# A change to a kernel

A Trainium2 kernel in raw Bass. Each change is traced through the code before it is run; then its result is given, and at the end why.

## The inputs

From the reference program:

~~~python
kernel_name = 'mk_lm_tower_d2_tok_ids256_r4_019969'
~~~

The reference program's inputs, by name, type and shape:

~~~text
x: int32 [64, 256]
L0_tok_emb_2: float32 [125000, 64]
L0_tok_emb_3: float32 [125000, 64]
L0_tok_emb_4: float32 [125000, 64]
L0_attn_kw1: float32 [64, 64]
L0_attn_kb1: float32 [64]
L0_attn_kw2: float32 [32, 64]
L0_attn_kb2: float32 [32]
L0_attn_qw1: float32 [64, 64]
L0_attn_qb1: float32 [64]
L0_attn_qw2: float32 [32, 64]
L0_attn_qb2: float32 [32]
L0_attn_vw: float32 [64, 64]
L0_attn_vb: float32 [64]
L0_ffn_W_gat: float32 [64, 16]
L0_ffn_att_src: float32 [4, 4]
L0_ffn_att_dst: float32 [4, 4]
L0_ffn_b_gat: float32 [16]
L0_ffn_ln_gamma: float32 [16]
L0_ffn_ln_beta: float32 [16]
L0_ffn_W1: float32 [4, 64, 128]
L0_ffn_b1: float32 [4, 128]
L0_ffn_W2: float32 [4, 128, 64]
L0_ffn_b2: float32 [4, 64]
L0_ffn_edge_index: int32 [2, 262144]
L1_attn_W_qkv: float32 [192, 64]
L1_attn_b_qkv: float32 [192]
L1_attn_kln_w: float32 [16, 1, 4]
L1_attn_kln_b: float32 [16, 1, 4]
L1_attn_vln_w: float32 [16, 1, 4]
L1_attn_vln_b: float32 [16, 1, 4]
L1_attn_W_proj: float32 [64, 64]
L1_attn_b_proj: float32 [64]
L1_ffn_attention_mask: float32 [8, 1, 1, 1024]
L1_ffn_wr: float32 [64, 1]
L1_ffn_br: float32 [1]
L1_ffn_w1: float32 [64, 256]
L1_ffn_b1: float32 [256]
L1_ffn_w2: float32 [256, 64]
L1_ffn_b2: float32 [64]
~~~

## The kernel

This version passes the check below. Parts that the changes do not touch are left out, as marked.

~~~python
from contextlib import ExitStack
import concourse.bass as bass
from concourse import mybir
ALU = mybir.AluOpType
ACT = mybir.ActivationFunctionType
AX = mybir.AxisListType
F32 = mybir.dt.float32
BF16 = mybir.dt.bfloat16
F32R = mybir.dt.float32r
I32 = mybir.dt.int32
I16 = mybir.dt.int16
U32 = mybir.dt.uint32
P = 128
B, T, D = 64, 256, 64
M = B * T
TILES = M // P
# ... lines 17 to 19 left out
ST = 4
SB = ST // 2
# ... lines 22 to 27 left out
EDGES = 262144
COLS = EDGES // P
NODE_COLS = M // P
ALL_COLS = COLS + NODE_COLS
# ... lines 32 to 34 left out
ROW = 24
# ... lines 36 to 38 left out
KEEP = T // 2 - 1
# ... lines 40 to 45 left out
CONST, CONST_N = columns([
    ("ident", 128), ("causal", 384), ("fold", 1), ("sin_scale", 1),
    ("sin_bias", 1), ("eps", 1), ("iota", 128), ("bit_sign", 7), ("before", 128), ("embed", 512),
    ("own_head", 128), ("zero", 1), ("flip", 7), ("all_but_last", 128), ("slice_at", 1), ("twice", 1), ("ones", 1), ("ones_row", 128),
# ... lines 50 to 59 left out
class Chain:
    def __init__(self, eng, sem):
        self.eng, self.sem, self.n = eng, sem, 0
    def step(self, ins):
        ins.then_inc(self.sem, 1)
        self.n += 1
    def settle(self):
        self.eng.wait_ge(self.sem, self.n)
def spread(ap, n):
    return ap.unsqueeze(len(ap.shape)).broadcast_to(list(ap.shape) + [n])
def repeat(ap, n):
    s = list(ap.shape)
# ... lines 72 to 78 left out
def exact_rows(do, v, to, row, part, rest, kept, C):
    for n in range(3):
        do(v.tensor_copy(to, row if n == 0 else rest))
        do(v.tensor_copy(part, to))
        do(v.tensor_tensor(rest, row if n == 0 else rest, part, ALU.subtract))
        if n == 0:
            do(v.tensor_scalar(kept, part, C("ident")[:, 0:1], None, ALU.mult))
        else:
            do(v.scalar_tensor_tensor(out=kept, in0=part, scalar=C("ident")[:, n:n + 1], in1=kept, op0=ALU.mult, op1=ALU.add))
    do(v.tensor_copy(to, kept))
CH = 32
CHUNKS = ALL_COLS // CH
PC = 12
GC = CH - PC
PAIRS = PC // 2
BLOCKS = 4
SIDES = TILES // BLOCKS
SIDE_AT, SIDE_BITS = 9, 5
# ... lines 97 to 103 stand in the diff
EN = ET * P
ESLOTS = TILES // ET
pool_cols = lambda t: t.rearrange("p (n c) -> p n c", c=CH)[:, :, 0:GC]
pe_cols = lambda t: t.rearrange("p (n c) -> p n c", c=CH)[:, :, GC:]
RINGS = 5
STAGES_OF_SORT = 189
LIST_AT = 15
# ... lines 111 to 113 left out
def front(nc, mem, ids, tables, edges, consts, weights, sorted_keys, table_dram):
    c, w, h, C, W = mem["c"], mem["w"], mem["h"], mem["C"], mem["W"]
    late, parts, xts = mem["late"], mem["parts"], mem["xts"]
    with ExitStack() as ctx:
        sb = lambda name, shape, dt=F32: ctx.enter_context(nc.sbuf_tensor("fr_" + name, shape, dt))
        ps = lambda name, shape: ctx.enter_context(nc.psum_tensor("fr_" + name, shape, F32))
        sems = []
        def sem(name):
            sems.append(ctx.enter_context(nc.semaphore("fr_" + name)))
            return sems[-1]
        rows = sb("rows", [P, TILES, 3], I32)
# ... lines 125 to 127 left out
        hashes, quot, quotf = triple(low[:, 0:3 * T]), triple(low[:, 3 * T:6 * T].bitcast(I32)), triple(low[:, 6 * T:9 * T])
        idf, idi = low[:, 9 * T:10 * T + 3], low[:, 10 * T + 4:11 * T + 4].bitcast(I32)
        ends = late[:, 0:2 * COLS].rearrange("p (two c) -> p two c", two=2)
        nodes, nodes2 = late[:, 2 * COLS:3 * COLS], late[:, 3 * COLS:4 * COLS]
        space = sb("space", [P, 2 * ALL_COLS])
        keys = [space[:, n * COLS:(n + 1) * COLS] for n in range(2)]
        key, tmp = (space[:, n * ALL_COLS:(n + 1) * ALL_COLS].bitcast(I32) for n in range(2))
# ... lines 135 to 139 left out
        junk, spare = sb("junk", [P, 2, ST, D]), sb("spare", [P, 1])
        away, var, std = (sb(n, [P, 2, TILES]) for n in ("away", "var", "std"))
        wx, wide = sb("wx", [P, 2, ROW]), sb("wide", [P, 2, 16])
        tab = sb("tab", [P, TILES, ROW])
# ... lines 144 to 147 left out
        p_hid, p_ph = (p[:].rearrange("p (kq t) -> p kq t", kq=2) for p in (p_b, p_c))
# ... lines 149 to 151 left out
        s_const, s_ids, s_edges, s_weights = sem("const"), sem("ids"), sem("edges"), sem("weights")
        s_dve, s_act, s_hash, s_idx_t, s_rows, s_iota = sem("dve"), sem("act"), sem("hash"), sem("idxt"), sem("rows"), sem("iota")
        s_landed = [sem("landed%d" % r) for r in range(RINGS)]
        s_turn_go, s_turned, s_turn_read = sem("turngo"), sem("turned"), sem("turnread")
        s_tops, s_tops_back, s_sorted = sem("tops"), sem("topsback"), sem("sorted")
        s_tops_w, s_low_w, s_keys, s_tab_w = sem("topsw"), sem("loww"), sem("keys"), sem("tabw")
        s_emb, s_ev, s_std0, s_std1, s_near0, s_near1, s_x0, s_x1, s_xt_p, s_xt, s_x1_p, s_x1t, s_wx = (
            sem(n) for n in ("emb", "ev", "std0", "std1", "near0", "near1", "x0", "x1", "xtp", "xt", "x1p", "x1t", "wx"))
        s_hid_p, s_hid, s_v, s_val, s_ph, s_u, s_fold, s_phi, s_sc, s_sm, s_out, s_res, s_tab_p, s_tab = (
            sem(n) for n in ("hidp", "hid", "v", "val", "ph", "u", "fold", "phi", "sc", "sm", "out", "res", "tabp", "tab"))
        ident = C("ident")
# ... lines 163 to 174 left out
        def _(sp):
            sp.dma_start(idi, ids).then_inc(s_ids, 16)
            sp.dma_start(c[:], consts).then_inc(s_const, 16)
            sp.dma_start(ends, edges.rearrange("two (p c) -> p two c", p=P)).then_inc(s_edges, 16)
# ... lines 179 to 189 left out
            sp.dma_start(sorted_keys[0:EDGES].rearrange("(p c) -> p c", p=P), keys[final]).then_inc(s_low_w, 16)
            sp.wait_ge(s_sorted, 2)
            sp.dma_start(sorted_keys[EDGES:].rearrange("(p c) -> p c", p=P), tops[final_top]).then_inc(s_low_w, 16)
            sp.wait_ge(s_low_w, 32)
            sp.dma_start(key, sorted_keys.rearrange("(p c) -> p c", p=P).bitcast(I32)).then_inc(s_keys, 16)
# ... lines 195 to 199 left out
        def _(pool):
            nc.gpsimd.iota(nodes, pattern=[[-1, COLS]], base=EDGES - 1, channel_multiplier=-COLS).then_inc(s_iota, 1)
            pool.wait_ge(s_rows, 1)
            for s in range(SLOTS):
# ... lines 204 to 206 left out
                for n in range(3):
                    for t in range(ST):
                        pool.indirect_dma_start(
                            out=ring[:, r, n, t, :], out_offset=None, in_=tables[n],
                            in_offset=bass.IndirectOffsetOnAxis(ap=rows[:, s * ST + t, n:n + 1].bitcast(U32), axis=0),
                        ).then_inc(s_landed[r], 16)
        @block.scalar
        def _(act):
# ... lines 215 to 247 left out
            for s in range(STEPS):
                before = s - 1
                if is_slot(before):
                    act.wait_ge(s_fold, before + 1)
# ... lines 252 to 262 left out
                if is_slot(s):
                    act.wait_ge(s_hid_p, s * 2 + 2)
                    for kq in range(2):
                        a.activation(hid[:, kq], p_hid[:, kq], ACT.Tanh, bias=W("q_b1" if kq else "k_b1")).then_inc(s_hid, 1)
# ... lines 267 to 280 left out
                if is_slot(before):
                    act.wait_ge(s_out, before + 1)
# ... lines 283 to 286 left out
                    act.wait_ge(s_res, before + 1)
# ... lines 288 to 291 left out
                if is_slot(s):
                    act.wait_ge(s_v, s + 1)
                    a.activation(val[:].rearrange("p two b d -> p (two b d)"), p_v, ACT.Copy).then_inc(s_val, 1)
# ... lines 295 to 298 left out
        def _(dve):
# ... lines 300 to 318 left out
            v.tensor_copy(rows[:].rearrange("p (b two) n -> p n two b", two=2),
                          idx_t.rearrange("p (n two) b -> p n two b", two=2)).then_inc(s_rows, 1)
# ... lines 321 to 334 left out
            def score_weights():
# ... lines 336 to 341 left out
                dve.sem_inc(s_wx, 1)
# ... lines 343 to 385 left out
            def exchange(arr, step, lo_from=None):
                pairs = lambda t: t.rearrange("p (n two d) -> p n two d", two=2, d=step)
# ... lines 388 to 397 left out
                if lo_from is not None:
                    dve.sem_inc(s_turn_read, 1)
# ... lines 400 to 403 left out
            def turn(arr):
                turns[0] += 1
                dve.sem_inc(s_turn_go, 1)
                if arr == "k":
                    between(done[0] + 1.3)
                dve.wait_ge(s_turned, turns[0])
                return turned[:, 0:COLS if arr == "k" else P]
# ... lines 411 to 459 left out
            dve.sem_inc(s_sorted, 1)
# ... lines 461 to 464 left out
            dve.sem_inc(s_sorted, 1)
# ... lines 466 to 471 left out
                    ch.step(v.tensor_scalar(mem["first"][:], key[:, 0:1], 15, M - 1, ALU.logical_shift_right, ALU.bitwise_and))
# ... lines 473 to 481 left out
                    ch.step(v.tensor_copy(mem["first_keep"][:], keep[:, 0:1]))
# ... lines 483 to 496 left out
        def _(pe):
# ... lines 498 to 506 left out
            def turn(arr, buffer):
                turns[0] += 1
                pe.wait_ge(s_turn_go, turns[0])
                pe.wait_ge(s_ev, embeds[0])
                if values[0]:
                    pe.wait_ge(s_val, values[0])
                for b in range((COLS if arr == "k" else P) // P):
                    mm = pe.transpose(turned[:, b * P:b * P + P], kept[arr][buffer][:, b * P:b * P + P], ident)
                mm.then_inc(s_turned, 1)
# ... lines 516 to 550 left out
            for s in range(STEPS):
                before = s - 1
                t = step_time(s)
                turn_at(t + 0.1)
                if is_slot(s):
# ... lines 556 to 558 left out
                    for half in range(2):
                        mm = pe.transpose(p_xt[:, half * P:half * P + P], x0[:, half].rearrange("p b d -> p (b d)"), ident)
                    mm.then_inc(s_xt_p, 1)
                turn_at(t + 0.9)
                if is_slot(before):
                    pe.wait_ge(s_phi, before + 1)
# ... lines 565 to 568 left out
                for last in lasts(s):
# ... lines 570 to 574 left out
                    for two in range(2):
                        mm = pe.transpose(p_x1[:, two * P:two * P + P], x1[:, 2 * two:2 * two + 2].rearrange("p two d -> p (two d)"), ident)
# ... lines 577 to 579 left out
                if is_slot(before):
                    if before >= 1:
                        pe.wait_ge(s_res, before)
                    pe.wait_ge(s_val, before + 1)
                    pe.matmul(p_o, ident, h[:, slot(before)].rearrange("p t d -> p (t d)"), start=True, stop=False, skip_group_check=True)
                turn_at(t + 2.2)
                if is_slot(s):
                    pe.wait_ge(s_xt, s + 1)
                    if is_slot(before):
                        pe.wait_ge(s_sm, before * SB + 2)
                    for kq in range(2):
                        pe.matmul(p_hid[:, kq], W("q_w1" if kq else "k_w1"), xt[:], start=True, stop=True).then_inc(s_hid_p, 1)
# ... lines 592 to 601 left out
                if is_slot(before):
                    for b in range(SB):
                        pe.wait_ge(s_sm, before * SB + b + 1)
# ... lines 605 to 609 left out
                if is_slot(s):
# ... lines 611 to 614 left out
                    for half in range(2):
                        mm = pe.matmul(p_v[:, half * P:half * P + P], xt[:, half * P:half * P + P], W("v_w"), start=False, stop=(half == 1), skip_group_check=True)
# ... lines 617 to 621 left out
def edge_stream(nc, mem, sorted_keys, table_dram, state_dram, y_dram):
    with ExitStack() as ctx:
        sb = lambda name, shape, dt: ctx.enter_context(nc.sbuf_tensor(name, shape, dt))
        sem = lambda name: ctx.enter_context(nc.semaphore("es_" + name))
        ps = lambda name, shape: ctx.enter_context(nc.psum_tensor(name, shape, F32))
        C, W, xts, parts = mem["C"], mem["W"], mem["xts"], mem["parts"]
        src, side, keep, starts, drop, within, moved = (mem[n] for n in ("src", "side", "keep", "starts", "drop", "within", "moved"))
        away = sb("es_away", [P, 2, 4 * P], F32)
        pick = sb("es_pick", [P, PICKS, BLOCKS, 4 * P], F32R)
# ... lines 631 to 639 stand in the diff
        att = sb("es_att", [P, 2, PC, 16], F32)
        row0 = sb("es_row0", [P, ROW], F32)
        got = sb("es_got", [P, 2, CH, ROW], F32)
        a_self = sb("es_aself", [P, 4, CH], F32)
        a_dst = sb("es_adst", [P, 2, 4, CH], F32)
        e = sb("es_e", [P, 4, CH], F32)
        diff = sb("es_diff", [P, 2, CH, 4], F32)
        ex = sb("es_ex", [P, 2, CH, 4], F32)
        st = sb("es_st", [P, 2, CH + 1, ROW], F32)
        hid, y = sb("ex_hid", [P, 2, EN], F32), sb("ex_y", [P, ET, EXPERTS * D], F32)
# ... lines 650 to 662 stand in the diff
            states = state_dram.rearrange("(p c) r -> p c r", p=P)
            for r in range(2):
                sp.sem_inc(s_stored[r], 16)
            sp.sem_inc(s_y_out, 16)
            def load(n, r):
                sp.dma_start(away[:, r], rows[n:n + 1, :].broadcast_to([P, 4 * P])).then_inc(s_away[r], 16)
            sp.wait_ge(s_turned, 2)
            full = ROWS_T // P
            by_block = indices[0:full * P * P].rearrange("(b c p) -> c b p", b=full, p=P)
            sp.dma_start(by_block, turned[:, 0:full * P].rearrange("c (b p) -> c b p", p=P)).then_inc(s_rows, 16)
            sp.dma_start(indices[full * P * P:].rearrange("(c p) -> c p", p=P), turned[0:ROWS_T - full * P, full * P:full * P + P]).then_inc(s_rows, 16)
# ... lines 674 to 679 left out
            def turn(i, with_experts, loads=6):
                for r in range(2):
                    c = i * 2 + r
                    def next_load(k):
                        if r * 3 + k < loads:
                            sp.wait_ge(s_pick, c * 3 + 6 + k)
                            load(c * 3 + 7 + k, (r + 1 + k) % 2)
                    next_load(0)
                    sp.wait_ge(s_state, c + 1)
                    sp.dma_start(states[:, bass.ds(c * CH, CH), :], st[:, r, 1:, :]).then_inc(s_stored[r], 16)
                    next_load(1)
                    next_load(2)
                    if with_experts:
                        sp.wait_ge(s_y, c + 2)
                        sp.dma_start(y_dram.rearrange("(s t p) f -> s p t f", p=P, t=ET)[c:c + 1].rearrange("s p t f -> (s p) t f"), y[:]).then_inc(s_y_out, 16)
            for i in range(ESLOTS // 2):
                turn(i, True)
            turn(ESLOTS // 2, False, 5)
            turn(ESLOTS // 2 + 1, False, 0)
            sp.wait_ge(s_y_out, 16 * (ESLOTS + 1))
            for r in range(2):
                sp.wait_ge(s_stored[r], 16 * (CHUNKS // 2 + 1))
        @block.gpsimd
# ... lines 703 to 713 stand in the diff
                    pool.wait_ge(s_free[r], n // 2)
                for k in range(GC):
                    if n and k % 4 == 0 and k:
# ... lines 717 to 733 stand in the diff
            act.wait_ge(s_turned_p, 1)
            last, full = ROWS_T % P, ROWS_T // P * P
            p_turned = p_got[:].rearrange("p q n -> p (q n)")
            a.activation(turned[:, 0:full], p_turned[:, 0:full], ACT.Copy).then_inc(s_turned, 1)
            a.activation(turned[0:last, full:full + P], p_turned[0:last, full:full + P], ACT.Copy).then_inc(s_turned, 1)
            def picks(nth, g, r, loaded):
                act.wait_ge(s_away[r], loaded * 16)
                for k in range(BLOCKS):
                    a.activation(pick[:, g, k], away[:, r], ACT.Square, bias=C("away")[:, k:k + 1]).then_inc(s_act, 1)
                act.wait_ge(s_act, nth * BLOCKS)
                a.activation(pick[:, g], pick[:, g], ACT.Relu, scale=-1.0, bias=C("ones")).then_inc(s_pick, 1)
# ... lines 745 to 749 left out
            def turn(i, with_experts, count=6):
                for r in range(2):
                    c = i * 2 + r
                    def next_pick(k):
                        if r * 3 + k < count:
                            act.wait_ge(s_got_p, c * PAIRS + 6 + 2 * k)
                            n = r * 3 + 5 + k
                            picks(c * 3 + 6 + k, (2 + k) % PICKS, n % 2, i * 3 + n // 2 + 1)
                    next_pick(0)
                    if with_experts:
                        act.wait_ge(s_hid_p, c * EXPERTS + 2)
                        for n in range(2):
                            a.activation(hid[:, n], p_hid[:, n], ACT.Gelu, bias=W("e_b1")[:, n:n + 1]).then_inc(s_hid, 1)
                    act.wait_ge(s_diff, c + 1)
                    a.activation(ex[:], diff[:], ACT.Exp).then_inc(s_ex, 1)
                    next_pick(1)
                    if with_experts:
                        act.wait_ge(s_hid_p, c * EXPERTS + 4)
                        for n in range(2):
                            act.wait_ge(s_y_p, c * EXPERTS + n + 1)
                            a.activation(hid[:, n], p_hid[:, n], ACT.Gelu, bias=W("e_b1")[:, n + 2:n + 3]).then_inc(s_hid, 1)
                    next_pick(2)
                    if with_experts:
                        act.wait_ge(s_y_p, c * EXPERTS + EXPERTS)
                        act.wait_ge(s_y_out, c * 16 + 16)
                        a.activation(y[:], p_y[:], ACT.Copy).then_inc(s_y, 1)
            for i in range(ESLOTS // 2):
                turn(i, True)
            turn(ESLOTS // 2, False)
# ... lines 779 to 800 stand in the diff
                if not (first and q < BANKS // 2):
                    pe.wait_ge(s_taken, n * PAIRS + q - BANKS // 2 + 1)
                for c in range(2):
                    at = q % 2 * 2 + c
# ... lines 805 to 809 left out
            def expert(c, n):
                both = xts[:, c:c + 1].rearrange("p one n -> p (one n)")
                for t in range(ET):
                    mm = pe.matmul(p_hid[:, n % 2, t * P:t * P + P], W("e_w1_odd" if t else "e_w1")[:, n * HID:n * HID + HID], both, start=True, stop=True)
# ... lines 814 to 816 left out
                for t in range(ET):
                    mm = pe.matmul(p_y[:, t, n * D:n * D + D], hid[:, n % 2, t * P:t * P + P], W("e_w2")[:, n * D:n * D + D], start=False, stop=True, skip_group_check=True)
                mm.then_inc(s_y_p, 1)
            pe.wait_ge(s_turned, 2)
# ... lines 821 to 833 stand in the diff
                    if r < pairs:
                        pair(c + 1, 2)
                    if with_experts:
                        pe.wait_ge(s_y, c + 1)
                        for t in range(ET):
                            pe.matmul(p_y[:, t, :], C("ones_row")[0:1], W("e_b2")[0:1], start=(t == 0), stop=False, skip_group_check=True)
                        output(c, 0)
                        output(c, 1)
                        expert(c, 2)
                        expert(c, 3)
                    if r < pairs:
                        pair(c + 1, 3)
                        pair(c + 1, 4)
                    if with_experts:
                        output(c, 2)
                        output(c, 3)
                    if r < pairs:
# ... lines 851 to 857 stand in the diff
            ch = Chain(dve, s_dve)
            v = nc.vector
            ch.step(v.memset(st[:, 1, CH, 0:4], -BIG))
            ch.step(v.memset(st[:, 1, CH, 4:ROW], 0.0))
            dve.wait_ge(s_row0, 16)
            ch.step(v.tensor_copy(a_dst[:, 1, :, CH - 1], row0[:, 20:24]))
            ch.settle()
            def sides(n):
                ch.step(v.tensor_tensor(bits[:], spread(side[:, n:n + 1, :].rearrange("p n c -> p (n c)"), SIDE_BITS), repeat(powers[:], PC), ALU.bitwise_and)); ch.settle()
            def take(n, r, q):
                dve.wait_ge(s_got_p, n * PAIRS + q + 1)
                at = p_got[:, 2 * q % BANKS:2 * q % BANKS + 2]
                for b in range(SIDE_BITS - 1, -1, -1):
                    half = 16 << b
                    ch.step(v.copy_predicated(at[:, :, 0:half], spread(bits[:, 2 * q:2 * q + 2, b], half), at[:, :, half:2 * half])); ch.settle()
                ch.step(v.tensor_copy(got[:, r, GC + 2 * q:GC + 2 * q + 2, 0:16], at[:, :, 0:16])); ch.settle()
                dve.sem_inc(s_taken, 1)
            def scores(r):
                for n, name in enumerate(("att_src", "att_dst")):
                    ch.step(v.tensor_tensor(att[:, n], got[:, r, GC:, 0:16], repeat(W(name), PC), ALU.mult))
                ch.settle()
                for n in range(2):
                    ch.step(v.tensor_reduce(got[:, r, GC:, 16 + 4 * n:20 + 4 * n], att[:, n].rearrange("p t (h e) -> p t h e", e=EXPERTS), AX.X, ALU.add))
# ... lines 881 to 930 stand in the diff
                    late_ch.step(v.tensor_tensor(moves[1], moves[0], old, ALU.mult)); late_ch.settle()
                    late_ch.step(v.tensor_tensor(new, old, moves[1], ALU.subtract)); late_ch.settle()
# ... lines 933 to 946 stand in the diff
                    cols = bass.ds(c * CH, CH)
                    dve.wait_ge(s_landed[r], (i + 1) * (16 * GC))
                    g = got[:, r]
                    ch.step(v.tensor_tensor(a_self[:], g[:, :, 20:24].rearrange("p c k -> p k c"), repeat(starts[:, cols], 4), ALU.mult)); ch.settle()
                    for k in range(4):
                        ch.step(v.tensor_tensor_scan(a_dst[:, r, k], keep[:, cols], a_self[:, k], a_dst[:, 1 - r, k, CH - 1:CH], ALU.mult, ALU.add))
                    ch.settle()
                    ch.step(v.tensor_tensor(e[:], g[:, :, 16:20].rearrange("p c k -> p k c"), a_dst[:, r], ALU.add)); ch.settle()
                    ch.step(v.scalar_tensor_tensor(out=e[:], in0=e[:], scalar=0.2, in1=e[:], op0=ALU.mult, op1=ALU.max)); ch.settle()
                    dve.wait_ge(s_stored[r], (i + 1) * 16)
                    ch.step(v.tensor_copy(st[:, r, 0, :], st[:, 1 - r, CH, :]))
                    ch.settle()
                    for k in range(4):
                        ch.step(v.tensor_tensor_scan(st[:, r, 1:, k], drop[:, cols], e[:, k], st[:, r, 0, k:k + 1], ALU.add, ALU.max))
                    ch.settle()
                    ch.step(v.tensor_tensor(diff[:, 0], st[:, r, 0:CH, 0:4], st[:, r, 1:, 0:4], ALU.subtract))
                    ch.step(v.tensor_tensor(diff[:, 1], e[:].rearrange("p k c -> p c k"), st[:, r, 1:, 0:4], ALU.subtract))
                    ch.settle()
                    v.tensor_tensor(diff[:, 0], diff[:, 0], spread(drop[:, cols], 4), ALU.add).then_inc(s_diff, 1)
                    if r < takes:
                        sides(c + 1)
                        for q in range(0, 2):
                            take(c + 1, 1 - r, q)
                    dve.wait_ge(s_ex, c + 1)
                    for k in range(4):
                        ch.step(v.tensor_tensor_scan(st[:, r, 1:, 4 + k], ex[:, 0, :, k], ex[:, 1, :, k], st[:, r, 0, 4 + k:5 + k], ALU.mult, ALU.add))
                    for k in range(4):
                        ch.step(v.tensor_tensor(msg[:, :, 4 * k:4 * k + 4], g[:, :, 4 * k:4 * k + 4], spread(ex[:, 1, :, k], 4), ALU.mult))
                    ch.settle()
                    dve.sem_inc(s_free[r], 1)
                    for j in range(16):
                        ch.step(v.tensor_tensor_scan(st[:, r, 1:, 8 + j], ex[:, 0, :, j // 4], msg[:, :, j], st[:, r, 0, 8 + j:9 + j], ALU.mult, ALU.add))
                    ch.settle()
                    dve.sem_inc(s_state, 1)
                    if listings is not None:
                        listing(listings + r)
                    if r < takes:
# ... lines 984 to 990 stand in the diff
            for i in range(LISTED, TURNS - 1):
# ... lines 992 to 999 stand in the diff
    with ExitStack() as ctx:
        sb = lambda name, shape, dt: ctx.enter_context(nc.sbuf_tensor("jr_" + name, shape, dt))
        ps = lambda name, shape: ctx.enter_context(nc.psum_tensor("jr_" + name, shape, F32))
        sem = lambda name: ctx.enter_context(nc.semaphore("jr_" + name))
        pos_f, skip, to, row = sb("posf", [P, 1], F32), sb("skip", [P, 1], F32), sb("to", [P, 1], I32), sb("row", [P, ROW], F32)
# ... lines 1005 to 1015 left out
        s_dve, s_row, s_wide, s_tr, s_ex, s_exd, s_car, s_back, s_ex2, s_ex2d, s_new, s_scat = (
            sem(n) for n in ("dve", "row", "wide", "tr", "ex", "exd", "car", "back", "ex2", "ex2d", "new", "scat"))
        block = ctx.enter_context(nc.Block())
        @block.vector
        def _(dve):
            ch = Chain(dve, s_dve)
# ... lines 1022 to 1027 left out
            dve.sem_inc(s_wide, 1)
# ... lines 1029 to 1034 left out
            ch.step(v.tensor_tensor(df[:, 0], car[:, 0, 0:P], car[:, 0, 1:], ALU.subtract))
            ch.step(v.tensor_tensor(df[:, 1], tr[:, 0], car[:, 0, 1:], ALU.subtract)); ch.settle()
            v.tensor_tensor(df[:, 0], df[:, 0], tr[:, 3], ALU.add).then_inc(s_ex, 1)
# ... lines 1038 to 1044 left out
            dve.sem_inc(s_car, 1)
            ch.step(v.tensor_copy(pos_f[:], mem["first_end"][:]))
            ch.step(v.tensor_scalar(skip[:], mem["first_keep"][:], -float(1 << 20), float(1 << 20), ALU.mult, ALU.add)); ch.settle()
# ... lines 1048 to 1056 left out
            ch.step(v.tensor_tensor(d2[:, 0], cin[:, 0], m16[:], ALU.subtract))
            ch.step(v.tensor_tensor(d2[:, 1], mine[:, 0], m16[:], ALU.subtract)); ch.settle()
            dve.sem_inc(s_ex2, 1)
# ... lines 1060 to 1066 left out
            dve.sem_inc(s_new, 1)
# ... lines 1068 to 1078 left out
        def _(act):
            act.wait_ge(s_ex, 1)
# ... lines 1081 to 1084 left out
        def _(pool):
            at = lambda t: bass.IndirectOffsetOnAxis(ap=t[:, 0:1].bitcast(U32), axis=0)
            pool.indirect_dma_start(out=row[:], out_offset=None, in_=state_dram, in_offset=at(mem["first_end"])).then_inc(s_row, 16)
            pool.wait_ge(s_new, 1)
            pool.indirect_dma_start(out=state_dram, out_offset=at(to), in_=new[:], in_offset=None,
                                    bounds_check=EDGES + M - 1, oob_is_err=False).then_inc(s_scat, 16)
            pool.wait_ge(s_scat, 16)
def graph_experts(nc, mem, ids, tables, edges, consts, weights, sorted_keys, table_dram, state_dram, y_dram, out):
    with ExitStack() as ctx:
        sb = lambda name, shape, dt: ctx.enter_context(nc.sbuf_tensor(name, shape, dt))
        mem.update(first=sb("first", [P, 1], I32), has_start=sb("has_start", [P, 1], F32),
                   first_keep=sb("first_keep", [P, 1], F32), last=sb("last", [P, ROW], F32),
                   first_end=sb("first_end", [P, 1], I32), node_end=sb("node_end", [P, TILES], I32))
        with nc.sbuf_tensor("late", [P, 4 * COLS], I32) as late, nc.sbuf_tensor("parts", [P, PARTS, BLOCKS, SIDES * 16], F32R) as parts:
# ... lines 1099 to 1113 left out
def back(nc, mem, state_dram, y_dram, out):
    h, xc, C, W = mem["h"], mem["xc"], mem["C"], mem["W"]
    RG = 16
# ... lines 1117 to 1121 left out
    with ExitStack() as ctx:
        sb = lambda name, shape, dt=F32: ctx.enter_context(nc.sbuf_tensor("bk_" + name, shape, dt))
        ps = lambda name, shape: ctx.enter_context(nc.psum_tensor("bk_" + name, shape, F32))
        sem = lambda name: ctx.enter_context(nc.semaphore("bk_" + name))
# ... lines 1126 to 1138 left out
        bias, ones = sb("bias", [P, SB * 2 * D + D], BF16), sb("ones", [P, P], BF16)
# ... lines 1140 to 1143 left out
        same, order, same_best, need, one = sb("same", [B, T]), sb("order", [B, T]), sb("samebest", [B, KEEP]), sb("need", [B, 1]), sb("one", [B, T])
        b_xt, b_q, b_kvm, b_x3 = (ps("p" + n, [P, 512]) for n in ("xt", "q", "kvm", "x3"))
        p_kv = [ps("pkv%d" % r, [P, 512]) for r in range(2)]
        p_hid = ps("phid", [P, SB, 512])
# ... lines 1148 to 1152 left out
        (s_var, s_norm, s_kvm, s_rt, s_x2, s_xc3, s_sum3, s_x3, s_y, s_bias, s_dve) = (
            sem(n) for n in ("var", "norm", "kvm", "rt", "x2", "xc3", "sum3", "x3", "y", "bias", "dve"))
        (s_xt, s_sq, s_qt, s_std, s_gj, s_std3, s_x3t, s_hid, s_yt) = (
            sem(n) for n in ("xt", "sq", "qt", "std", "gj", "std3", "x3t", "hid", "yt"))
        (s_xt_p, s_kv_p, s_q_p, s_kvm_p, s_o_p, s_prj_p, s_x3_p, s_hid_p, s_yt_p, s_y_p, s_rw_p) = (
            sem(n) for n in ("xtp", "kvp", "qp", "kvmp", "op", "prjp", "x3p", "hidp", "ytp", "yp", "rwp"))
        s_hx2, s_kv, s_hx3, s_sd = (sem(n) for n in ("hx2", "kv", "hx3", "sd"))
        s_var_g, s_std_g, s_less, s_exp, s_read, s_xc2, s_sq2, s_sum2, s_std2, s_used = (
            sem(n) for n in ("varg", "stdg", "less", "exp", "read", "xc2", "sq2", "sum2", "std2", "used"))
        s_w, s_w_p, s_kept, s_kept_p, s_done, s_out = (sem(n) for n in ("w", "wp", "kept", "keptp", "done", "out"))
        s_landed, s_y_in = ([sem(n + "0"), sem(n + "1")] for n in ("landed", "yin"))
# ... lines 1164 to 1173 left out
        def _(sp):
# ... lines 1175 to 1181 left out
            for n in range(PIECES):
                sp.wait_ge(s_done, n + 1)
                b = slice(n * B // PIECES, (n + 1) * B // PIECES)
                sp.dma_start(out.rearrange("b (two p) d -> p b two d", p=P)[:, b], h[:, pieces(n)].rearrange("p (b two) d -> p b two d", two=2)).then_inc(s_out, 16)
            sp.wait_ge(s_out, 16 * PIECES)
        @block.gpsimd
        def _(pool):
            def gather(g, these):
                if g >= 2:
                    pool.wait_ge(s_read, g - 1)
                for t in these:
                    pool.indirect_dma_start(out=ring[:, g % 2, t, :], out_offset=None, in_=state_dram,
                                            in_offset=bass.IndirectOffsetOnAxis(ap=mem["node_end"][:, g * RG + t:g * RG + t + 1].bitcast(U32), axis=0)).then_inc(s_landed[g % 2], 16)
# ... lines 1195 to 1211 left out
        def _(act):
# ... lines 1213 to 1233 left out
            for n in range(STEPS):
# ... lines 1235 to 1241 left out
                if is_slot(last):
# ... lines 1243 to 1245 left out
                    for m in range(2):
                        a.activation(hid[:, m].rearrange("p (b t) -> p b t", b=SB), p_hid[:, :, m * T:m * T + T], ACT.Gelu_apprx_tanh, bias=W("m_b1")[:, m:m + 1]).then_inc(s_hid, 1)
                if q == 2 and g + 1 < GN:
                    gate_squares(g + 1)
                if is_slot(joined):
# ... lines 1251 to 1253 left out
                    a.activation(gj[:, joined % 2].rearrange("p two b d -> p (two b d)"), p_prj, ACT.Gelu).then_inc(s_gj, 1)
# ... lines 1255 to 1284 left out
                if is_slot(last):
                    act.wait_ge(s_y_p, last + 1)
                    a.activation(by_half(xc[:, slot(last)]), p_y.rearrange("p (two b d) -> p two b d", two=2, b=SB), ACT.Copy).then_inc(s_y, 1)
# ... lines 1288 to 1299 left out
        def _(dve):
# ... lines 1301 to 1306 left out
            def gate_sums(g):
# ... lines 1308 to 1312 left out
                dve.sem_inc(s_read, 1)
                do(v.tensor_tensor(sums, sums, repeat(W("b_gat"), RG), ALU.add))
            def gate_spread(g):
# ... lines 1316 to 1319 left out
                v.tensor_reduce(sd_g[:], sq_g[:], AX.X, ALU.add).then_inc(s_var_g, 1)
# ... lines 1321 to 1330 left out
            def gate_pick(g, n):
                do(v.tensor_reduce(best[:, n], sc[:], AX.X, ALU.max))
                if n == 1:
                    v.tensor_tensor(less[:], best[:, 1], best[:, 0], ALU.subtract).then_inc(s_less, 1)
# ... lines 1335 to 1353 left out
            def gate_total(g):
                y = y_in[g % 2]
                do(v.tensor_tensor(total[:], y[:, :, 0:2], y[:, :, 2:4], ALU.add))
                dve.sem_inc(s_used, 1)
# ... lines 1358 to 1366 left out
            def norm_sums(g):
                dve.wait_ge(s_sq2, g + 1)
                v.tensor_reduce(rstd2[:, tiles(g)], sq_h[:], AX.X, ALU.add).then_inc(s_sum2, 1)
# ... lines 1370 to 1376 left out
            dve.sem_inc(s_bias, 1)
# ... lines 1378 to 1419 left out
            for n in range(STEPS):
# ... lines 1421 to 1449 left out
                if is_slot(new):
# ... lines 1451 to 1453 left out
                    v.tensor_reduce(sd[:], sq_kv[:], AX.X, ALU.add).then_inc(s_var, 1)
# ... lines 1455 to 1463 left out
            dve.sem_inc(s_w, 1)
# ... lines 1465 to 1580 left out
def lm_tower_kernel(nc, ids, emb_2, emb_3, emb_4, edges, consts, weights, scratch, out):
    sorted_keys, table_dram, state_dram, top_dram, _, _, y_dram = scratch
    with ExitStack() as ctx:
        sb = lambda name, shape, dt: ctx.enter_context(nc.sbuf_tensor(name, shape, dt))
        mem = {"c": sb("consts", [P, CONST_N], F32), "w": sb("weights", [P, WEIGHT_N], F32),
               "h": sb("h", [P, TILES, D], F32), "mean": sb("mean", [P, TILES], F32), "rstd": sb("rstd", [P, TILES], F32),
               "top_dram": top_dram}
# ... lines 1588 to 1592 left out
def shape_constants():
# ... lines 1594 to 1598 left out
    c = {
# ... lines 1600 to 1603 left out
        "iota": np.tile(p[None], (P, 1)), "bit_sign": np.stack(bits, 1),
# ... lines 1605 to 1615 left out
def lay_out_weights(a):
# ... lines 1617 to 1624 left out
    def twice(m):
# ... lines 1626 to 1652 left out
def kernel(**inputs):
# ... lines 1654 to 1662 left out
    scratch = [nc.dram_tensor(n, shape, F32, kind="Internal").ap() for n, shape in (
# ... lines 1664 to 1668 left out
~~~

## The check

Each version is built for the chip and then run in the instruction-level simulator with its race detector on. The run must end, and the outputs must be finite and agree with the reference within bounds. A version can fail by a data race, a semaphore race, a deadlock, NaN or inf, wrong values, a read of memory that it has not written, or a refusal by the build. The simulator fills memory that was never written with NaN and refuses most reads of bytes that still belong to an earlier tile.

## Change 1, to the kernel above

~~~diff
--- before.py
+++ after.py
@@ -97,7 +97,8 @@
 PARTS = 2
 BANKS = 6
 PICKS = PC // 4
-WORDS = (ALL_COLS + 2) // 2
+WORDS = (ALL_COLS + P) // 2
+STRIPS = 2 * WORDS // P
 SHIFTS = 12
 ROWS_T = CHUNKS * PC
 ET = 2
@@ -631,9 +632,8 @@
         spare = sb("es_spare", [P, 2 * WORDS], F32)
         turned = spare[:, 0:7 * P]
         moves = [spare[:, n * WORDS:(n + 1) * WORDS].bitcast(I16) for n in range(2)]
-        base, place, at_node = sb("es_base", [P, 4], F32), sb("es_place", [P, 3], I32), sb("es_atnode", [P, TILES], I32)
-        line, one_hot, steps = sb("es_line", [1, 2, P], F32), sb("es_onehot", [P, 2, P], F32), sb("es_steps", [P, 2, P], F32)
-        gone = sb("es_gone", [P, TILES], I16)
+        base, place, node = sb("es_base", [P, 4], F32), sb("es_place", [P, 3], I32), sb("es_node", [P, TILES], I32)
+        one_hot, ends = sb("es_onehot", [P, 2 * P], F32), sb("es_ends", [P, TILES], F32)
         powers = sb("es_powers", [P, SIDE_BITS], I32)
         bits = sb("es_bits", [P, PC, SIDE_BITS], I32)
         msg = sb("es_msg", [P, CH, 16], F32)
@@ -650,13 +650,13 @@
         p_hid, p_y = ps("ex_phid", [P, 2, EN]), ps("ex_py", [P, ET, EXPERTS * D])
         p_got = ps("es_pgot", [P, BANKS, SIDES * 16])
         s_hid_p, s_hid, s_y_p, s_y, s_y_out = (sem(n) for n in ("hidp", "hid", "yp", "y", "yout"))
-        s_dve, s_act, s_row0, s_diff, s_ex, s_state, s_adr, s_adr_p, s_late, s_list, s_list_w, s_gone = (
-            sem(n) for n in ("dve", "act", "row0", "diff", "ex", "state", "adr", "adrp", "late", "list", "listw", "gone"))
+        s_dve, s_act, s_row0, s_diff, s_ex, s_state, s_late, s_node, s_list, s_ends = (
+            sem(n) for n in ("dve", "act", "row0", "diff", "ex", "state", "late", "node", "list", "ends"))
         s_turned_p, s_turned, s_rows, s_pick, s_got_p, s_taken = (
             sem(n) for n in ("turnedp", "turned", "rows", "pick", "gotp", "taken"))
         s_landed, s_free, s_stored, s_away = ([sem(n + "0"), sem(n + "1")] for n in ("landed", "free", "stored", "away"))
         block = ctx.enter_context(nc.Block())
-        listed, indices = sorted_keys[0:P * WORDS], sorted_keys[P * WORDS:P * WORDS + ROWS_T * P]
+        indices = sorted_keys[0:ROWS_T * P]
         rows = indices.rearrange("(n c) -> n c", c=4 * P)
         @block.sync
         def _(sp):
@@ -703,11 +703,7 @@
         def _(pool):
             pool.indirect_dma_start(out=row0[:], out_offset=None, in_=table_dram,
                                     in_offset=bass.IndirectOffsetOnAxis(ap=mem["first"][:, 0:1].bitcast(U32), axis=0)).then_inc(s_row0, 16)
-            node = 0
-            def find(count):
-                for t in range(node, node + count):
-                    pool.indirect_dma_start(out=gone[:, t:t + 1], out_offset=None, in_=listed.bitcast(I16).rearrange("(n one) -> n one", one=1),
-                                            in_offset=bass.IndirectOffsetOnAxis(ap=at_node[:, t:t + 1].bitcast(U32), axis=0)).then_inc(s_gone, 16)
+            nc.gpsimd.iota(node[:], pattern=[[P, TILES]], base=0, channel_multiplier=1).then_inc(s_node, 1)
             for n in range(CHUNKS):
                 r = n % 2
                 if n >= 2:
@@ -717,17 +713,6 @@
                         pool.wait_ge(s_got_p, min(n, CHUNKS - 1) * PAIRS - 4 + k // 4)
                     pool.indirect_dma_start(out=got[:, r, k, :], out_offset=None, in_=table_dram,
                                             in_offset=bass.IndirectOffsetOnAxis(ap=src[:, n, k:k + 1].bitcast(U32), axis=0)).then_inc(s_landed[r], 16)
-                if n == LIST_AT:
-                    pool.wait_ge(s_list, 1)
-                    pool.dma_start(listed.bitcast(I16).rearrange("(p c) -> p c", p=P), moved[SHIFTS % 2]).then_inc(s_list_w, 16)
-                if n == LIST_AT + 1:
-                    pool.wait_ge(s_list_w, 16)
-                    pool.wait_ge(s_adr, 6)
-                if n > LIST_AT:
-                    count = 2 if n < CHUNKS - 24 else 3
-                    find(count)
-                    node += count
-            assert node == TILES
         @block.scalar
         def _(act):
             a = nc.scalar
@@ -779,22 +764,16 @@
             turn(ESLOTS // 2 + 1, False, 1)
         @block.tensor
         def _(pe):
-            p_line, p_weight, p_prefix = p_hid[0:1, 0, 0:P], p_hid[:, 0, P:P + 1], p_hid[:, 0, P + 1:P + 2]
-            p_steps, p_node = p_hid[:, 1, 0:P], p_hid[:, 1, P:2 * P]
+            p_ends = p_hid[:].rearrange("p two n -> p (two n)")[:, 0:TILES]
             for b in range(-(-ROWS_T // P)):
                 n = min(P, ROWS_T - b * P)
                 mm = pe.transpose(p_got[:].rearrange("p q n -> p (q n)")[0:n, b * P:b * P + P], within[:, b * P:b * P + n], C("ident"))
             mm.then_inc(s_turned_p, 1)
-            pe.wait_ge(s_adr, 1)
-            pe.transpose(p_line, base[:, 0:1], C("ident")).then_inc(s_adr_p, 1)
-            pe.wait_ge(s_adr, 2)
-            pe.matmul(p_weight, line[0:1, 1], C("ones")[0:1], start=True, stop=True).then_inc(s_adr_p, 1)
-            pe.wait_ge(s_adr, 3)
-            pe.matmul(p_steps, one_hot[:, 0], one_hot[:, 1], start=True, stop=True).then_inc(s_adr_p, 1)
-            pe.wait_ge(s_adr, 4)
-            pe.matmul(p_prefix, C("before"), base[:, 2:3], start=True, stop=True).then_inc(s_adr_p, 1)
-            pe.wait_ge(s_adr, 5)
-            pe.transpose(p_node, steps[:, 1], C("ident")).then_inc(s_adr_p, 1)
+            def node_ends():
+                pe.wait_ge(s_list, 1)
+                for n in range(STRIPS):
+                    mm = pe.matmul(p_ends, spare[:, n * P:n * P + P], one_hot[:, STRIPS - n:STRIPS - n + TILES], start=(n == 0), stop=(n == STRIPS - 1))
+                mm.then_inc(s_ends, 1)
             def pair(n, q, first=False):
                 if q % 2 == 0:
                     pe.wait_ge(s_pick, n * PICKS + q // 2 + 1)
@@ -821,13 +800,14 @@
             pe.sem_inc(s_y, 1)
             for q in range(PAIRS):
                 pair(0, q, True)
-            pe.wait_ge(s_adr, 6)
-            def turn(i, with_experts, pairs=2):
+            def turn(i, with_experts, pairs=2, ends=False):
                 for r in range(2):
                     c = i * 2 + r
                     if r < pairs:
                         pair(c + 1, 0)
                         pair(c + 1, 1)
+                    if ends and r == 0:
+                        node_ends()
                     if with_experts:
                         expert(c, 0)
                         expert(c, 1)
@@ -851,7 +831,7 @@
                         pair(c + 1, 5)
             for i in range(ESLOTS // 2):
                 turn(i, True)
-            turn(ESLOTS // 2, False)
+            turn(ESLOTS // 2, False, ends=True)
             turn(ESLOTS // 2 + 1, False, 1)
         @block.vector
         def _(dve):
@@ -881,50 +861,26 @@
                 ch.settle()
             for b in range(SIDE_BITS):
                 ch.step(v.memset(powers[:, b:b + 1], 1 << b))
-            p_line, p_weight, p_prefix = p_hid[0:1, 0, 0:P], p_hid[:, 0, P:P + 1], p_hid[:, 0, P + 1:P + 2]
-            p_steps, p_node = p_hid[:, 1, 0:P], p_hid[:, 1, P:2 * P]
-            ch.step(v.tensor_copy(base[:, 0:1], mem["first"][:])); ch.settle()
-            ch.step(v.tensor_tensor(base[:, 0:1], base[:, 0:1], mem["first_keep"][:], ALU.add)); ch.settle()
-            dve.sem_inc(s_adr, 1)
-            ch.step(v.tensor_scalar(base[:, 1:2], base[:, 0:1], -1.0, None, ALU.add)); ch.settle()
-            ch.step(v.tensor_copy(place[:, 0:1], base[:, 1:2])); ch.settle()
-            ch.step(v.tensor_scalar(place[:, 1:2], place[:, 0:1], 7, None, ALU.logical_shift_right))
-            ch.step(v.tensor_scalar(place[:, 2:3], place[:, 0:1], P - 1, None, ALU.bitwise_and)); ch.settle()
-            ch.step(v.tensor_copy(base[:, 2:4], place[:, 1:3])); ch.settle()
-            ch.step(v.tensor_scalar(one_hot[:, 0], C("iota"), base[:, 2:3], None, ALU.is_equal))
-            dve.wait_ge(s_adr_p, 1)
-            ch.step(v.tensor_copy(line[0:1, 0], p_line))
-            ch.step(v.memset(line[0:1, 1, 0:1], 0.0)); ch.settle()
-            ch.step(v.tensor_tensor(line[0:1, 1, 1:P], line[0:1, 0, 0:P - 1], line[0:1, 0, 1:P], ALU.subtract)); ch.settle()
-            ch.step(v.tensor_scalar(line[0:1, 1, 1:P], line[0:1, 1, 1:P], 2.0 * WORDS, None, ALU.add)); ch.settle()
-            dve.sem_inc(s_adr, 1)
-            dve.wait_ge(s_adr_p, 2)
-            ch.step(v.tensor_copy(base[:, 1:2], p_weight)); ch.settle()
-            ch.step(v.tensor_scalar(one_hot[:, 1], C("iota"), base[:, 3:4], base[:, 1:2], ALU.is_equal, ALU.mult)); ch.settle()
-            dve.sem_inc(s_adr, 1)
-            dve.wait_ge(s_adr_p, 3)
-            ch.step(v.tensor_scalar(steps[:, 0], p_steps, 1.0, None, ALU.add)); ch.settle()
-            ch.step(v.tensor_reduce(base[:, 2:3], steps[:, 0], AX.X, ALU.add))
-            ch.step(v.memset(steps[:, 1], 1.0)); ch.settle()
-            dve.sem_inc(s_adr, 1)
-            dve.wait_ge(s_adr_p, 4)
-            ch.step(v.tensor_copy(base[:, 3:4], p_prefix)); ch.settle()
-            ch.step(v.tensor_tensor_scan(steps[:, 1], steps[:, 1], steps[:, 0], base[:, 3:4], ALU.mult, ALU.add)); ch.settle()
-            dve.sem_inc(s_adr, 1)
-            dve.wait_ge(s_adr_p, 5)
-            ch.step(v.tensor_copy(at_node[:], p_node)); ch.settle()
-            dve.sem_inc(s_adr, 1)
+            p_ends = p_hid[:].rearrange("p two n -> p (two n)")[:, 0:TILES]
             sides(0)
             for q in range(PAIRS):
                 take(0, 0, q)
             scores(0)
             late_ch = Chain(dve, s_late)
             def listing(n):
+                if n > SHIFTS + 2:
+                    return
                 if n == 0:
+                    late_ch.step(v.tensor_copy(base[:, 0:1], mem["first"][:]))
                     late_ch.step(v.tensor_tensor_scan(spare[:, 0:ALL_COLS], keep, keep, 0.0, ALU.add, ALU.max)); late_ch.settle()
-                    late_ch.step(v.tensor_tensor(moved[0][:, 0:ALL_COLS], spare[:, 0:ALL_COLS], starts, ALU.mult))
-                    late_ch.step(v.tensor_copy(moved[0][:, ALL_COLS:ALL_COLS + 1], spare[:, ALL_COLS - 1:ALL_COLS]))
-                    late_ch.step(v.memset(moved[0][:, ALL_COLS + 1:], 0)); late_ch.settle()
+                    late_ch.step(v.scalar_tensor_tensor(out=base[:, 0:1], in0=base[:, 0:1], scalar=P - 1.0, in1=mem["first_keep"][:], op0=ALU.add, op1=ALU.add)); late_ch.settle()
+                    late_ch.step(v.tensor_copy(place[:, 0:1], base[:, 0:1])); late_ch.settle()
+                    late_ch.step(v.tensor_scalar(place[:, 1:2], place[:, 0:1], 7, None, ALU.logical_shift_right))
+                    late_ch.step(v.tensor_scalar(place[:, 2:3], place[:, 0:1], P - 1, None, ALU.bitwise_and)); late_ch.settle()
+                    late_ch.step(v.tensor_copy(base[:, 0:2], place[:, 1:3])); late_ch.settle()
+                    late_ch.step(v.tensor_scalar(base[:, 2:3], base[:, 1:2], -1.0, float(P), ALU.mult, ALU.add)); late_ch.settle()
+                    late_ch.step(v.memset(moved[0][:, 0:P], 0))
+                    late_ch.step(v.scalar_tensor_tensor(out=moved[0][:, P:], in0=spare[:, 0:ALL_COLS], scalar=base[:, 2:3], in1=starts, op0=ALU.add, op1=ALU.mult)); late_ch.settle()
                 elif n <= SHIFTS:
                     old, new, by = moved[(n - 1) % 2], moved[n % 2], 1 << (n - 1)
                     late_ch.step(v.tensor_scalar(moves[0], old, n - 1, 1, ALU.logical_shift_right, ALU.bitwise_and)); late_ch.settle()
@@ -933,14 +889,26 @@
                     left = 2 * WORDS - by
                     if left > 0:
                         late_ch.step(v.tensor_tensor(new[:, 0:left], new[:, 0:left], moves[1][:, by:], ALU.max)); late_ch.settle()
+                elif n == SHIFTS + 1:
+                    dense, kind = moved[SHIFTS % 2], moved[1 - SHIFTS % 2]
+                    late_ch.step(v.tensor_scalar(kind, dense, 0, None, ALU.is_gt))
+                    late_ch.step(v.scalar_tensor_tensor(out=base[:, 2:3], in0=base[:, 0:1], scalar=-float(P), in1=C("slice_at"), op0=ALU.mult, op1=ALU.add)); late_ch.settle()
+                    late_ch.step(v.scalar_tensor_tensor(out=spare[:], in0=dense, scalar=base[:, 2:3], in1=kind, op0=ALU.add, op1=ALU.mult))
+                    for half in range(2):
+                        late_ch.step(v.tensor_scalar(base[:, 3:4], base[:, 0:1], float(STRIPS - 1 - half * P), None, ALU.add)); late_ch.settle()
+                        late_ch.step(v.tensor_scalar(one_hot[:, half * P:half * P + P], C("iota"), base[:, 3:4], None, ALU.is_equal)); late_ch.settle()
+                    dve.sem_inc(s_list, 1)
                 else:
-                    rows_of = moved[SHIFTS % 2]
-                    late_ch.step(v.tensor_copy(base[:, 0:1], rows_of[:, 0:1])); late_ch.settle()
-                    late_ch.step(v.tensor_tensor(base[:, 0:1], base[:, 0:1], C("slice_at"), ALU.add)); late_ch.settle()
-                    late_ch.step(v.tensor_scalar(base[:, 0:1], base[:, 0:1], 0.0, None, ALU.max)); late_ch.settle()
-                    late_ch.step(v.tensor_copy(mem["first_end"][:], base[:, 0:1]))
-                    late_ch.step(v.tensor_scalar(rows_of, rows_of, C("twice"), None, ALU.subtract)); late_ch.settle()
-                    dve.sem_inc(s_list, 1)
+                    dense, kind = moved[SHIFTS % 2], moved[1 - SHIFTS % 2]
+                    late_ch.step(v.scalar_tensor_tensor(out=kind, in0=dense, scalar=-4096.0, in1=kind, op0=ALU.add, op1=ALU.mult)); late_ch.settle()
+                    late_ch.step(v.tensor_reduce(base[:, 2:3], kind, AX.X, ALU.min)); late_ch.settle()
+                    late_ch.step(v.scalar_tensor_tensor(out=base[:, 2:3], in0=base[:, 2:3], scalar=4096.0 - P, in1=base[:, 1:2], op0=ALU.add, op1=ALU.add)); late_ch.settle()
+                    late_ch.step(v.tensor_scalar(base[:, 2:3], base[:, 2:3], float(ALL_COLS), C("slice_at"), ALU.min, ALU.add)); late_ch.settle()
+                    late_ch.step(v.tensor_scalar(base[:, 2:3], base[:, 2:3], 0.0, None, ALU.max)); late_ch.settle()
+                    late_ch.step(v.tensor_copy(mem["first_end"][:], base[:, 2:3]))
+                    dve.wait_ge(s_node, 1)
+                    late_ch.step(v.tensor_copy(ends[:], node[:])); late_ch.settle()
+                    late_ch.step(v.scalar_tensor_tensor(out=ends[:, TILES - 1:], in0=C("ident")[:, P - 1:P], scalar=float(EDGES), in1=ends[:, TILES - 1:], op0=ALU.mult, op1=ALU.add)); late_ch.settle()
             def turn(i, takes=2, listings=None):
                 for r in range(2):
                     c = i * 2 + r
@@ -984,7 +952,7 @@
                         for q in range(2, PAIRS):
                             take(c + 1, 1 - r, q)
                         scores(1 - r)
-            LISTED = (SHIFTS + 2) // 2
+            LISTED = (SHIFTS + 4) // 2
             for i in range(LISTED):
                 turn(i, listings=2 * i)
             TURNS = CHUNKS // 2
@@ -992,8 +960,8 @@
                 turn(i)
             turn(TURNS - 1, 1)
             ch.step(v.tensor_copy(mem["last"][:], st[:, 1, CH, :]))
-            dve.wait_ge(s_gone, 16 * TILES)
-            ch.step(v.scalar_tensor_tensor(out=mem["node_end"][:], in0=gone[:], scalar=-1.0, in1=at_node[:], op0=ALU.add, op1=ALU.add))
+            dve.wait_ge(s_ends, 1)
+            ch.step(v.tensor_tensor(mem["node_end"][:], p_ends, ends[:], ALU.add))
             ch.settle()
 def join_runs(nc, mem, state_dram):
     C = mem["C"]
~~~

### Trace

1. Hunks in order.
 - Constants: `WORDS` goes from 1089 to (2176+128)/2 = 1152, and `STRIPS` = 2304/128 = 18.
 - Buffers: `at_node`, `line`, `steps` and `gone` go; `node`, `ends` and a flat `one_hot` [P,256] come; `spare` becomes [P,2304].
 - Semaphores: adr, adr_p, list_w and gone go; node and ends come. `indices` starts at word 0 of `sorted_keys`.
 - Pool: the listing DMA and `find` go, an iota comes.
 - PE: the address matmuls go, `node_ends()` comes, called in turn 32.
 - DVE: the address preamble goes; `listing` n=0, 13 and 14 are rewritten; `LISTED` = 8; the end adds `p_ends` and `ends`.

2. Constants and shapes. ALL_COLS = 2048+128 = 2176. `moved[0][:, P:]` must hold 2176 columns. The old code laid `moved` out as `(p c)` over `P*WORDS` words of int16, so its row is 2*WORDS = 2304, and 2304-128 = 2176 matches `spare[:, 0:ALL_COLS]` and `starts`. Its allocation is left out. Visible SBUF growth per partition: spare +504, ends +512; removed: line 1024, steps 1024, gone 256. The net is 1288 bytes smaller, `moved` left aside.

3. `indices = sorted_keys[0:ROWS_T * P]`: 816*128 = 104448 words, and rows of 512 give 204 = 68*3. The old occupant `listed` has lost both its writer and its readers. The front's reload of `sorted_keys` belongs to an earlier block; in this block no second party remains on these bytes.

4. Removed waits. Does anything else rest on `s_adr`? PE's `s_adr` 6 kept `expert(0,0)` from overwriting `p_hid` while DVE read address results there; those reads are gone. Pool's `s_list`, `s_list_w` and `s_adr` waits guarded only `find`. PE still has `pe.wait_ge(s_turned, 2)` before `pair` reuses `p_got`. SP's DMAs from `turned` (in `spare`) precede listing(0) through rows, load, pick, pair and take, as before.

5. Listing n=0. `base` 0 = first+127+first_keep, split into block b0 (>>7) and offset b1 (&127), with settles between dependent ops. The first copy and the scan are settled together before the add. `base[:, 2:3]` = 128-b1, at least 1. `moved[0][:, 0:P]` is zeroed and the rest is (keeps + 128 - b1)*starts, so all 2304 elements are written. Each start at column col, the k-th of its slice, has distance d = col-k+128-b1 and sits at 128+col, so it lands at b1+k, at most 127+2175 = 2302. Distances reach at most 2176+128 = 2304, under 4096, so 12 shifts suffice.

6. Can two entries collide while shifting low bits first? Distances are nondecreasing, and d2-d1 is at most p2-p1-1. A difference of low parts is either negative or at most d2-d1, so positions stay distinct. At n=12, `by` = 2048 and `left` = 256, within range. `moved[1]` is written whole at n=1 by the subtract.

7. Listing n=13. `dense` = moved[0], `kind` = moved[1]. The settle after the `base` 2 step covers `kind` too. `spare[:]` is written whole, 2304 fp32, overwriting the `moves` views whose last use was n=12. Two half loops set one_hot to 1 at x = b0+17. The settles precede `dve.sem_inc(s_list, 1)`, so a completed chain backs the release. The settles between dependent steps matter too, because the Trainium skill says the Vector engine's drain does not make a same-engine read-after-write safe.

8. Matmul indices. `one_hot[:, STRIPS - n:STRIPS - n + TILES]` spans 18..145 at n=0, 9..136 at n=9 and 1..128 at n=17, inside 256. A 1 at x = b0+17 gives t = b0-1+n. Slot j = b1+k in strip n, column m, thus goes to node 128(b0-1)+j = first+first_keep+k-1, the node before the k-th start. Partition 0 has b0=0, b1=127, so its slot 127 belongs to node -1 and x=17 is outside 18..145: dropped.

9. Value. The wanted end is slice start+col-1 = slice start - 1 + d + j - 128. With u = 128(b0-1)+j this is slice_at + d - 128*b0 + u, if `slice_at` already holds the -1. The constant's line is left out, but the old `first_end` = first distance + `slice_at`, clamped at 0, needs exactly that. The matmul delivers d + slice_at - 128*b0 and `ends` adds u. The last node has no following start, so its sum is 0 and `ident`'s last column adds 262144 to 16383, the final state row. Magnitudes stay below 2^24, exact in fp32, and the rhs is 0 or 1.

10. Listing n=14. `kind` = (dense-4096)*kind stays within int16. The minimum is the first start's distance minus 4096; adding 4096-128+b1 gives its column. With no start it is 3968+b1, clamped to 2176, matching the old sentinel. Adding `slice_at` and clamping at 0 gives `first_end`. Every dependent step is settled. `spare` and `one_hot` are not written, so PE's later reads are undisturbed. `s_node` comes from the pool's iota, its second instruction, so the wait is met early.

11. Loop extent. `LISTED` = 8 gives listings 0..15; n=15 returns at `if n > SHIFTS + 2`. n=13 falls in turn 6 and n=14 in turn 7, so `s_list` is raised long before PE asks for it in turn 32. PE there has issued pairs 0 and 1 of chunk 65; no cycle appears.

12. PSUM. `p_hid` is 2*256 fp32, one bank, and `p_ends` is its first 128 columns. Could ScalarE still be reading it? Turn 31's `output(63, 3)` consumes `hid` written by that Gelu; its wait is among left-out lines, but `s_hid` exists for it. `output(63, 2)` and `output(63, 3)` precede `node_ends` in PE order. Turns 32 and 33 run no experts, so nobody writes the bank afterwards. The Trainium skill says the first matmul of a group clears written bits over the bank; no other live group is there, and the other 17 matmuls accumulate with start false.

13. Final read. `dve.wait_ge(s_ends, 1)` is met by the increment on the last matmul, and matmuls complete in order by the Trainium skill. The add takes one PSUM input and one SBUF input, fp32 into int32 `node_end`; indices [p,t] = node 128t+p match `ends`. A settle follows before the block ends.

14. Forecast. The remaining doubt is unseen allocation of `moved` and the unseen `slice_at`. The riskiest new access is PE's write of `p_ends` over `p_hid`, closed by `output(63, 3)` ahead of it and `s_ends` after it. No fault is met, and a pass is expected.

Verdict before the run: it passes the check (chance of passing: 86 in 100).

### Result

The version failed with a data race.

~~~text
RaceCondition: Single-core race (core 0)
READ(es_powers) without proper synchronization with prior op WRITE(es_powers) which is DVE instruction #822, but this READ is only synchronized with DVE instructions through #821.
Prior Instruction I-22511 : DVE Memset wait:S[es_dve]>=3 out=[dt.int32@es_powers_set:[[5, 128], [1, 1]]] mode=Const constant=1  update:S[es_dve]++1
Current Instruction I-22516 : DVE TensorTensor out=[dt.int32@es_bits_set:[[60, 128], [1, 60]]] in=[dt.int32@late_set+1360:[[8192, 128], [1, 12], [0, 5]], dt.int32@es_powers_set:[[5, 128], [0, 12], [1, 5]]] op=AluOpType.bitwise_and  update:S[es_dve]++1
~~~

## Trying a fix

The message names the bitwise_and of `sides(0)`, I-22516, which reads `es_powers` while DVE instruction #822, the memset of constant 1 (I-22511), is still open; DVE is synchronized only through #821. The loop `ch.step(v.memset(powers[:, b:b + 1], 1 << b))` issues five memsets, the first under the wait `S[es_dve]>=3` left by the earlier settle, and counts them without waiting. Before the change, the next line was `ch.step(v.tensor_copy(base[:, 0:1], mem["first"][:])); ch.settle()`, whose settle covered them too. Removing the address preamble set the fault off: `sides(0)` now follows, and its own settle comes after its read. All five increments have to be waited for before that read. One `ch.settle()` behind the loop supplies that and reaches every later `sides`. The rewritten listings settle before each dependent read.

~~~diff
--- before.py
+++ after.py
@@ -862,4 +862,5 @@
             for b in range(SIDE_BITS):
                 ch.step(v.memset(powers[:, b:b + 1], 1 << b))
+            ch.settle()
             p_ends = p_hid[:].rearrange("p two n -> p (two n)")[:, 0:TILES]
             sides(0)
~~~

The added wait asks for `es_dve` 8, three earlier steps plus five memsets, all issued before it on the same engine, so it cannot deadlock and closes every element of `powers`. It changes no count or allocation. What remains is what the early stop hid: PE's write of `p_ends` over `p_hid`, the int16 arithmetic of listing 14 and the end-index values. The recount of these lines finds no second fault. Chance of passing: 88 in 100.

The patched version passed the check.

The run confirms that the one settle closes the race on `powers` and that nothing behind it stops the check; the patched version was not run on a chip. The patch cures the fault: DVE really waits for its five memsets before `sides(0)` reads them. Every part of the change stays. In the code before the change, two view assignments stood between the loop and the `ch.step(v.tensor_copy(base[:, 0:1], mem["first"][:])); ch.settle()` quoted as the next line; it was the next instruction. The printed lines show no other place to mend.

## Why change 1 failed

The rule is that a counted step is not a finished one: `step` attaches an increment and adds to the count but waits for nothing, and a later read of what the step wrote, on the same engine, needs a wait that covers the step or an explicit drain in between, here a `settle`. `sides` settles only after its own read. Before the change, the settles of the address preamble stood between the memsets and `sides(0)`, though none of them was there for `powers`.

On a chip: the Trainium skill says the Vector engine's drain does not make a same-engine read-after-write safe, and that one intervening op removed the stale read in its measurements. Column 0 has four ops between, but the column with `1 << 4` is written by the op directly before the reader, so stale bits, and wrong picks in chunk 0, are possible. Not run on a chip.

The trace in hindsight. Step 4 went wrong. It asked "Does anything else rest on `s_adr`?" and listed the waits of PE and Pool, but not the DVE block's own `ch.settle()` calls, which went with the address preamble. It looked at the removed preamble only for the buffers and semaphores that it named. Its sentence that the Pool's waits "guarded only `find`" is not exact either: the wait on `s_list` guarded the listing DMA, which the change also removes. Step 14's "No fault is met" is false as a result of step 4. The printed lines were enough: the loop over `powers` is context in the diff, `sides(0)` is kept, and the definition of `sides` shows where its settle stands. Step 7 even cites the Vector read-after-write rule, but applies it only inside `listing`.

The doubts that step 14 weighed, the allocation of `moved`, `slice_at` and PE's write of `p_ends`, did not stop the patched version.

To carry over. When a change removes a block of chained Vector instructions, list the settles that go with it, and check the writes and reads before the block that only those settles covered against the accesses after it that depend on them, on the same engine too, and also in buffers that the block never names.
